# Coarser semaphore counts in the projection front end, and a deeper PSUM line pipeline between TensorE and ScalarE in the edge-sum phase

A Trainium2 kernel in raw Bass, reviewed for correctness before it was run.

## The reference

~~~python
import numpy as np
import jax
import jax.numpy as jnp
def _softmax(x, axis=-1):
    return jax.nn.softmax(x, axis=axis)
def _gelu(x):
    return jax.nn.gelu(x, approximate=True)
def _silu(x):
    return jax.nn.silu(x)
def _sigmoid(x):
    return jax.nn.sigmoid(x)
def _layernorm(x, axis=-1, eps=1e-05):
    m = jnp.mean(x, axis=axis, keepdims=True)
    v = jnp.var(x, axis=axis, keepdims=True)
    return (x - m) / jnp.sqrt(v + eps)
def _scatter_add(tgt, idx, src, axis=0):
    return tgt.at[idx].add(src)
def _segment_sum(src, seg, n):
    return jax.ops.segment_sum(src, seg, n)
kernel_name = 'mk_gnn_preln_d1_gnn_r64_4a9130'
def setup_inputs(seed: int=0):
    np.random.seed(seed)
    _w = jnp.asarray
    def _rec_inputs():
        import jax
        import jax.numpy as jnp
        _gk = jax.random.key(seed)
        x = -0.0003713 + 1 * jax.random.normal(jax.random.fold_in(_gk, 1), (50000, 256), jnp.float32)
        src = jax.random.randint(jax.random.fold_in(_gk, 2), (12500,), 0, 50000, jnp.int32)
        dst = jnp.minimum((50000 * jax.random.uniform(jax.random.fold_in(_gk, 3), (12500,)) ** 2.0).astype(jnp.int32), 49999)
        _o = jnp.argsort(dst, stable=True)
        src = src[_o]
        dst = dst[_o]
        edge_type_2 = jax.random.randint(jax.random.fold_in(_gk, 12), (12500,), 0, 2, jnp.int32)
        edge_weight = jax.random.uniform(jax.random.fold_in(_gk, 13), (12500,), jnp.float32, 0.0, 0.999999)
        return (x, src, dst, edge_type_2, edge_weight)
    x, src, dst, edge_type_2, edge_weight = _rec_inputs()
    def _L0_gnn_setup():
        import jax, jax.numpy as jnp
        import numpy as np
        N, E = (50000, 12500)
        IN_CH, H, C = (256, 8, 32)
        HID = H * C
        T = 2
        FFN = 4 * HID
        EPS = 1e-05
        def _layernorm(h, g, b):
            mu = jnp.mean(h, axis=-1, keepdims=True)
            var = jnp.mean(jnp.square(h - mu), axis=-1, keepdims=True)
            return (h - mu) * jax.lax.rsqrt(var + EPS) * g + b
        def _gat_forward(x, edge_index, edge_type, edge_weight, W_src, W_dst, att_src, att_dst, bias, ln1_g, ln1_b, ln2_g, ln2_b, ffn_W1, ffn_b1, ffn_W2, ffn_b2):
            n = x.shape[0]
            loop = jnp.arange(n, dtype=edge_index.dtype)
            src = jnp.concatenate([edge_index[0], loop])
            dst = jnp.concatenate([edge_index[1], loop])
            etype = jnp.concatenate([edge_type, jnp.zeros((n,), edge_type.dtype)])
            ew = jnp.concatenate([edge_weight, jnp.ones((n,), edge_weight.dtype)])
            x_src = (x @ W_src.T).reshape(n, H, C)
            x_dst = (x @ W_dst.T).reshape(n, H, C)
            xs_j = x_src[src]
            xd_i = x_dst[dst]
            a_s = att_src[etype]
            a_d = att_dst[etype]
            alpha = jnp.sum(xs_j * a_s, axis=-1) + jnp.sum(xd_i * a_d, axis=-1)
            alpha = jnp.where(alpha >= 0, alpha, 0.2 * alpha)
            m = jax.lax.stop_gradient(jax.ops.segment_max(alpha, dst, num_segments=n))
            a = jnp.exp(alpha - m[dst])
            denom = jax.ops.segment_sum(a, dst, num_segments=n)
            a = a / denom[dst]
            a = a * ew[:, None]
            msg = xs_j * a[:, :, None]
            out = jax.ops.segment_sum(msg, dst, num_segments=n)
            out = out.reshape(n, H * C) + bias
            h = _layernorm(out + x, ln1_g, ln1_b)
            ff = jax.nn.gelu(h @ ffn_W1.T + ffn_b1, approximate=False) @ ffn_W2.T + ffn_b2
            return _layernorm(h + ff, ln2_g, ln2_b)
        key = jax.random.key(seed)
        ks = jax.random.split(key, 16)
        s_in = 1.0 / np.sqrt(IN_CH)
        s_h = 1.0 / np.sqrt(HID)
        return {'x': jax.random.normal(ks[0], (N, IN_CH), jnp.float32), 'edge_index': jax.random.randint(ks[1], (2, E), 0, N, jnp.int32), 'edge_type': jax.random.randint(ks[2], (E,), 0, T, jnp.int32), 'edge_weight': jax.random.uniform(ks[3], (E,), jnp.float32), 'W_src': jax.random.normal(ks[4], (H * C, IN_CH), jnp.float32) * s_in, 'W_dst': jax.random.normal(ks[5], (H * C, IN_CH), jnp.float32) * s_in, 'att_src': jax.random.normal(ks[6], (T, H, C), jnp.float32) * (1.0 / np.sqrt(C)), 'att_dst': jax.random.normal(ks[7], (T, H, C), jnp.float32) * (1.0 / np.sqrt(C)), 'bias': jnp.zeros((HID,), jnp.float32), 'ln1_g': jnp.ones((HID,), jnp.float32), 'ln1_b': jnp.zeros((HID,), jnp.float32), 'ln2_g': jnp.ones((HID,), jnp.float32), 'ln2_b': jnp.zeros((HID,), jnp.float32), 'ffn_W1': jax.random.normal(ks[8], (FFN, HID), jnp.float32) * s_h, 'ffn_b1': jnp.zeros((FFN,), jnp.float32), 'ffn_W2': jax.random.normal(ks[9], (HID, FFN), jnp.float32) * (1.0 / np.sqrt(FFN)), 'ffn_b2': jnp.zeros((HID,), jnp.float32)}
    _L0_gnn_all = _L0_gnn_setup()
    _L0_gnn_in = {k: v for k, v in _L0_gnn_all.items() if k in ('W_src', 'W_dst', 'att_src', 'att_dst', 'bias', 'ln1_g', 'ln1_b', 'ln2_g', 'ln2_b', 'ffn_W1', 'ffn_b1', 'ffn_W2', 'ffn_b2')}
    del _L0_gnn_all
    return {'x': x, 'src': src, 'dst': dst, 'edge_type_2': edge_type_2, 'edge_weight': edge_weight, 'L0_gnn_W_src': _L0_gnn_in['W_src'], 'L0_gnn_W_dst': _L0_gnn_in['W_dst'], 'L0_gnn_att_src': _L0_gnn_in['att_src'], 'L0_gnn_att_dst': _L0_gnn_in['att_dst'], 'L0_gnn_bias': _L0_gnn_in['bias'], 'L0_gnn_ln1_g': _L0_gnn_in['ln1_g'], 'L0_gnn_ln1_b': _L0_gnn_in['ln1_b'], 'L0_gnn_ln2_g': _L0_gnn_in['ln2_g'], 'L0_gnn_ln2_b': _L0_gnn_in['ln2_b'], 'L0_gnn_ffn_W1': _L0_gnn_in['ffn_W1'], 'L0_gnn_ffn_b1': _L0_gnn_in['ffn_b1'], 'L0_gnn_ffn_W2': _L0_gnn_in['ffn_W2'], 'L0_gnn_ffn_b2': _L0_gnn_in['ffn_b2']}
def reference(x, src, dst, edge_type_2, edge_weight, L0_gnn_W_src, L0_gnn_W_dst, L0_gnn_att_src, L0_gnn_att_dst, L0_gnn_bias, L0_gnn_ln1_g, L0_gnn_ln1_b, L0_gnn_ln2_g, L0_gnn_ln2_b, L0_gnn_ffn_W1, L0_gnn_ffn_b1, L0_gnn_ffn_W2, L0_gnn_ffn_b2):
    import jax
    import jax.numpy as jnp
    def _L0_gnn_ref(x, edge_index, edge_type, edge_weight, W_src, W_dst, att_src, att_dst, bias, ln1_g, ln1_b, ln2_g, ln2_b, ffn_W1, ffn_b1, ffn_W2, ffn_b2):
        import jax, jax.numpy as jnp
        import numpy as np
        N, E = (50000, 12500)
        IN_CH, H, C = (256, 8, 32)
        HID = H * C
        T = 2
        FFN = 4 * HID
        EPS = 1e-05
        def _layernorm(h, g, b):
            mu = jnp.mean(h, axis=-1, keepdims=True)
            var = jnp.mean(jnp.square(h - mu), axis=-1, keepdims=True)
            return (h - mu) * jax.lax.rsqrt(var + EPS) * g + b
        def _gat_forward(x, edge_index, edge_type, edge_weight, W_src, W_dst, att_src, att_dst, bias, ln1_g, ln1_b, ln2_g, ln2_b, ffn_W1, ffn_b1, ffn_W2, ffn_b2):
            n = x.shape[0]
            loop = jnp.arange(n, dtype=edge_index.dtype)
            src = jnp.concatenate([edge_index[0], loop])
            dst = jnp.concatenate([edge_index[1], loop])
            etype = jnp.concatenate([edge_type, jnp.zeros((n,), edge_type.dtype)])
            ew = jnp.concatenate([edge_weight, jnp.ones((n,), edge_weight.dtype)])
            x_src = (x @ W_src.T).reshape(n, H, C)
            x_dst = (x @ W_dst.T).reshape(n, H, C)
            xs_j = x_src[src]
            xd_i = x_dst[dst]
            a_s = att_src[etype]
            a_d = att_dst[etype]
            alpha = jnp.sum(xs_j * a_s, axis=-1) + jnp.sum(xd_i * a_d, axis=-1)
            alpha = jnp.where(alpha >= 0, alpha, 0.2 * alpha)
            m = jax.lax.stop_gradient(jax.ops.segment_max(alpha, dst, num_segments=n))
            a = jnp.exp(alpha - m[dst])
            denom = jax.ops.segment_sum(a, dst, num_segments=n)
            a = a / denom[dst]
            a = a * ew[:, None]
            msg = xs_j * a[:, :, None]
            out = jax.ops.segment_sum(msg, dst, num_segments=n)
            out = out.reshape(n, H * C) + bias
            h = _layernorm(out + x, ln1_g, ln1_b)
            ff = jax.nn.gelu(h @ ffn_W1.T + ffn_b1, approximate=False) @ ffn_W2.T + ffn_b2
            return _layernorm(h + ff, ln2_g, ln2_b)
        return _gat_forward(x, edge_index, edge_type, edge_weight, W_src, W_dst, att_src, att_dst, bias, ln1_g, ln1_b, ln2_g, ln2_b, ffn_W1, ffn_b1, ffn_W2, ffn_b2)
    edge_index = jnp.stack([src, dst])
    h = jnp.maximum(_layernorm(x, axis=-1), 0.0)
    x = x + _L0_gnn_ref(h, edge_index, edge_type_2, edge_weight, L0_gnn_W_src, L0_gnn_W_dst, L0_gnn_att_src, L0_gnn_att_dst, L0_gnn_bias, L0_gnn_ln1_g, L0_gnn_ln1_b, L0_gnn_ln2_g, L0_gnn_ln2_b, L0_gnn_ffn_W1, L0_gnn_ffn_b1, L0_gnn_ffn_W2, L0_gnn_ffn_b2)
    return x
_drawn_inputs = setup_inputs
def setup_inputs(seed=0):
    import zlib
    import numpy as np
    out = dict(_drawn_inputs(seed))
    spreads = {'L0_gnn_bias': (0.0, 0.1),
     'L0_gnn_ln1_g': (1.0, 0.2),
     'L0_gnn_ln1_b': (0.0, 0.1),
     'L0_gnn_ln2_g': (1.0, 0.2),
     'L0_gnn_ln2_b': (0.0, 0.1),
     'L0_gnn_ffn_b1': (0.0, 0.1),
     'L0_gnn_ffn_b2': (0.0, 0.1)}
    factors = {}
    for name, (base, spread) in spreads.items():
        noise = np.random.default_rng([zlib.crc32(name.encode()), seed]).standard_normal(out[name].shape)
        drawn = base * np.exp(spread * noise) if base else spread * noise
        out[name] = jnp.asarray(drawn.astype(out[name].dtype))
    for name, factor in factors.items():
        out[name] = (out[name] * factor).astype(out[name].dtype)
    return out
~~~

## The kernel before

This version passed the check below.

Parts that the change does not touch are left out, as marked.

~~~python
from contextlib import ExitStack
import numpy as np
import concourse.bass as bass
from concourse import mybir
F32 = mybir.dt.float32
F32R = mybir.dt.float32r
I32 = mybir.dt.int32
ALU = mybir.AluOpType
ACT = mybir.ActivationFunctionType
AX = mybir.AxisListType.X
P = 128
TG = 4
GR = TG * P
HEADS = 8
BLOCKS = P // HEADS
EPS = 1e-5
BIG = 1e30
NODES = 50000
class Step:
    def __init__(self, k, off, turn=2):
        self.k, self.off, self.turn = k, off, turn
    def __add__(self, d):
# ... lines 23 to 43 left out
AB = 4
LAG = 2
XB = 4
RB = 4
MB = 4
SB = 20
SBN = 6
RO = 4
ENDS_KEPT = 4
SPLITS = 9
NB = 4
TURN_AT = (1, 8)
PLACE_AT = range(4, 49, 3)
RSTD_AT = (len(PLACE_AT) + 8, len(PLACE_AT) + 18, len(PLACE_AT) + 58)
STATS2_AT = 12
RELU2_AT = 26
def steps(eng, body, first, last, lo, hi, turn=2):
    for s in range(first, lo):
        body(Step(0, s, turn))
# ... lines 63 to 68 left out
def build(nc, x, ends_cols, next_cols, type_cols, weight_cols, dst_line, w_src_t, w_dst_t,
          att_src, att_dst, bias, g1, b1, g2, b2, g1_cols, b1_cols, w1_t, ffn_b1_cols, w2_t, ffn_b2, out):
    NROWS, D = x.shape
    NT = NODES // P + 1
    NG = (NT + TG - 1) // TG
    NR = NT * P
    NCH = next_cols.shape[1]
    EP = NCH * P
    BW = EP // BLOCKS
    NPAIR = NCH // 2
    C = D // HEADS
    KC = D // P
    F = w1_t.shape[1]
    MF = F // P
    SC = 2 * HEADS
    WV = D + 2 * SC
    EMPTY = EP
    SQ = 32
    QS = P // SQ
    NQ = GR // SQ
    assert D == KC * P and NODES < NR <= NROWS and NCH % 2 == 0 and NCH < P and EP % BLOCKS == 0 and NPAIR > max(RELU2_AT, PLACE_AT[-1]) and NCH > RSTD_AT[2] and D == 2 * P and QS * KC * SQ == D
    sums = nc.dram_tensor("sums", (EP + P, D), F32, kind="Internal").ap()
    row_of = [nc.dram_tensor(f"row_of_{i}", (NROWS + P, 1), I32, kind="Internal").ap() for i in range(RB)]
    msgs = nc.dram_tensor("msgs", (EP, D), F32, kind="Internal").ap()
    line = nc.dram_tensor("line", (EP + 2, 1), I32, kind="Internal").ap()
    s_src = nc.dram_tensor("s_src", (EP, 1), I32, kind="Internal").ap()
    s_type = nc.dram_tensor("s_type", (EP, 1), I32, kind="Internal").ap()
    s_weight = nc.dram_tensor("s_weight", (EP, 1), I32, kind="Internal").ap()
    h_rows = [nc.dram_tensor(f"h_rows_{i}", (GR, D), F32, kind="Internal").ap() for i in range(2)]
    z_rows = [nc.dram_tensor(f"z_rows_{i}", (GR, D), F32, kind="Internal").ap() for i in range(2)]
# ... lines 99 to 101 left out
    with ExitStack() as ctx:
        def sb(name, shape, dt=F32):
            return ctx.enter_context(nc.sbuf_tensor(name, shape, dt))
        def sem(name):
            return ctx.enter_context(nc.semaphore(name))
# ... lines 107 to 131 left out
        ARENA = 23552
# ... lines 133 to 189 left out
        edge_p, own_p = prob[:, 0:HEADS, :], prob[:, HEADS:2 * HEADS, :]
        distance, eq = part([4, P]), part([4, P])
        msg_soon = part([2 * SBN, D])
        used[0] = edges_end
# ... lines 194 to 221 left out
        def pb(name):
            return ctx.enter_context(nc.psum_tensor(name, [P, 2, 512], F32))
        ps_t, ps_x, ps_f, ps_a = pb("ps_t"), pb("ps_x"), pb("ps_f"), pb("ps_a")
        (weights_in, rows_in, cols_in, consts, setup_step, hidden_in, hidden_pe, hidden_made, proj_hi_ready, weights_split, line_in,
         flag_sum, flag_pe, flag_done, all_in, num_ready, rank_step, ranked, moved_copied, sorted_out, sorted_in, in_order,
         cols_ready, rows_cleared, empty_set, empty_stored, stat_step, x_stats, x_root, x_pow, x_rstd, x_scaled,
         h_ready, xt_turned, xt_hi, xt_lo, xs_done, xs_out, msg_made, alpha_ready, alpha_turned, alpha_copied, line_ch_in, bounds_step, bounds_turned, mask_step, masks_made,
         scan_step, ends_ready, ends_turned, carry_ready, carry_turned, diff_ready, exp_ready, sums_ready, sums_carried, coef_ready, coef_turned, coef_out,
         vals_ready, line_turned, distance_made, eq_ready, agg_done, rec_made, fix_in, fix_step, fix_pe, fix_made, fix_stored, target_ready, target_step, node_rows_set,
         sp_gate, pool_gate, dve_gate, node_rows_in,
         n_stats, n_prepared, n_pow, n_scaled, nh_ready, nt_turned, nt_hi, nt_lo, lifted,
# ... lines 233 to 238 left out
         cols_ready rows_cleared empty_set empty_stored stat_step x_stats x_root x_pow x_rstd x_scaled
         h_ready xt_turned xt_hi xt_lo xs_done xs_out msg_made alpha_ready alpha_turned alpha_copied line_ch_in bounds_step bounds_turned mask_step masks_made
         scan_step ends_ready ends_turned carry_ready carry_turned diff_ready exp_ready sums_ready sums_carried coef_ready coef_turned coef_out
         vals_ready line_turned distance_made eq_ready agg_done rec_made fix_in fix_step fix_pe fix_made fix_stored target_ready target_step node_rows_set
         sp_gate pool_gate dve_gate node_rows_in
         n_stats n_prepared n_pow n_scaled nh_ready nt_turned nt_hi nt_lo lifted
# ... lines 245 to 254 left out
        rows_stored = [sem(f"rows_stored_{i}") for i in range(RB)]
        gathered = [sem(f"gathered_{i}") for i in range(XB)]
        msg_loaded = [sem(f"msg_loaded_{i}") for i in range(SB // 2)]
        def wide(a, dims):
            return a.to_broadcast(dims)
        def records_stored(eng):
            for i in range(RO):
                eng.wait_ge(agg_stored[i], 16 * ((NPAIR + RO - 1 - i) // RO))
        def loaded(j):
            b = j.off % SB
            return msg_soon[:, 2 * b:2 * b + 2, :] if b < SBN else msg_late[:, 2 * (b - SBN):2 * (b - SBN) + 2, :]
        def load_ends(eng, c):
            to = 2 * (NPAIR - ENDS_KEPT)
            eng.dma_start(fix_ends[c:to:2, :, :], sums[0:EP].rearrange("(j p c) d -> c j p d", p=P, c=2)[c][0:NPAIR - ENDS_KEPT, 0:P:P - 1, :]).then_inc(fix_in, 16)
        def by_quarter(a):
            return a.rearrange("p (q b f) -> p q b f", q=QS, b=KC)
        def by_half(a):
            return a.rearrange("p (b q f) -> p q b f", q=QS, b=KC)
        def acc(i):
            return ps_a if i.par == 0 else ps_t
        def tiles(g):
            return min(TG, NT - TG * g.n)
        def node_buf(g):
            return (g.off + NPAIR) % NB
        def front_stats(eng, f):
            wait_count(eng, x_stats, TG * f.n)
            for t in range(TG):
                eng.bn_stats(stat[:, t, :], xb[:, f.off % XB, t, :]).then_inc(stat_step, 1)
            eng.wait_ge(stat_step, TG * f.n + TG)
            eng.sem_inc(dve_gate, 1)
            for t in range(TG):
                eng.bn_aggr(mv[:, f.off % 4, t, :], stat[:, t, :]).then_inc(x_stats, 1)
        def front_slots(q):
            return min(2, NPAIR - 2 * q), slice(2 * (q % 2), 2 * (q % 2) + min(2, NPAIR - 2 * q))
        def front_root(eng, q):
            pairs, at = front_slots(q)
            eng.wait_ge(x_stats, TG * (2 * q + pairs))
            eng.activation(root[:, at, :], mv[:, at, :, 1], ACT.Sqrt, bias=eps[:, :], scale=1.0).then_inc(x_root, 1)
        def front_rstd(eng, q):
            pairs, at = front_slots(q)
            eng.wait_ge(x_root, q + 1)
            wait_count(eng, h_ready, TG * (2 * q - 2))
            eng.reciprocal(root[:, at, :], root[:, at, :]).then_inc(x_pow, 1)
            eng.wait_ge(x_pow, 3 * q + 1)
            eng.scalar_tensor_tensor(out=rstd[:, at, :], in0=root[:, at, :], scalar=-0.5, in1=root[:, at, :],
                                     op0=ALU.mult, op1=ALU.mult).then_inc(x_pow, 1)
            eng.wait_ge(x_pow, 3 * q + 2)
            eng.scalar_tensor_tensor(out=newton[:, at, :], in0=mv[:, at, :, 1], scalar=EPS, in1=rstd[:, at, :],
                                     op0=ALU.add, op1=ALU.mult).then_inc(x_pow, 1)
            eng.wait_ge(x_pow, 3 * q + 3)
            eng.scalar_tensor_tensor(out=rstd[:, at, :], in0=newton[:, at, :], scalar=1.5, in1=root[:, at, :],
                                     op0=ALU.add, op1=ALU.mult).then_inc(x_rstd, 1)
            eng.wait_ge(x_rstd, q + 1)
            eng.scalar_tensor_tensor(out=shift[:, at, :], in0=mv[:, at, :, 0], scalar=-1.0, in1=rstd[:, at, :],
                                     op0=ALU.mult, op1=ALU.mult).then_inc(x_scaled, 1)
        def front_relu(eng, f):
            eng.wait_ge(x_scaled, f.n // 2 + 1)
            wait_count(eng, xt_turned, KC * (f.n - 1))
            for t in range(TG):
                eng.activation(h[:, f.par, t, :], xb[:, f.off % XB, t, :], ACT.Relu,
                               bias=shift[:, f.off % 4, t:t + 1], scale=rstd[:, f.off % 4, t:t + 1]).then_inc(h_ready, 1)
        def front_turn(eng, f):
            eng.wait_ge(h_ready, TG * f.n + TG)
            wait_count(eng, xt_lo, KC * f.n)
            for k in range(KC):
                for t in range(TG):
                    ins = eng.transpose(ps_t[:, k, t * P:(t + 1) * P], h[:, f.par, t, k * P:(k + 1) * P],
                                        ident[:, :])
                ins.then_inc(xt_turned, 1)
        def front_hi(eng, f):
            wait_count(eng, xs_done, TG * (f.n - 1))
            for k in range(KC):
                eng.wait_ge(xt_turned, KC * f.n + k + 1)
                eng.copy(zt[0][:, f.par, k, :], ps_t[:, k, :]).then_inc(xt_hi, 1)
        def front_lo(eng, f):
            wait_count(eng, xs_done, TG * (f.n - 1))
            for k in range(KC):
                eng.wait_ge(xt_hi, KC * f.n + k + 1)
                eng.tensor_tensor(zt[1][:, f.par, k, :], ps_t[:, k, :], zt[0][:, f.par, k, :].bitcast(F32),
                                  ALU.subtract).then_inc(xt_lo, 1)
        def front_project(eng, f, t, c1):
            if t == 0:
                eng.wait_ge(xt_lo, KC * f.n + KC)
            if t < 2:
                wait_count(eng, xs_out, 2 * (f.n - 1) + 1)
                to = ps_x[:, t, 0:c1]
            else:
                wait_count(eng, msg_made, 2 * (f.n - 2) + t - 1)
                wait_count(eng, xs_out, 2 * (f.n - 1))
                to = (ps_f if f.par == 0 else ps_a)[:, t - 2, 0:c1]
            n = 0
            for k in range(KC):
                for a, b in ((0, 0), (0, 1), (1, 0)):
                    ins = eng.matmul(to, zt[a][:, f.par, k, t * P:(t + 1) * P],
                                     proj[b][:, k, 0:c1], start=(n == 0), stop=(n == 3 * KC - 1))
                    n += 1
            ins.then_inc(xs_done, 1)
        PAIR_LOOP = (NPAIR, NPAIR, XB)
        SUM_LOOP = (NPAIR, NPAIR, SB)
        NODE_LOOP = (NG, NG, 4)
        block = ctx.enter_context(nc.Block())
        @block.sync
        def _(sp):
            sp.dma_start(edge_ends.rearrange("p c o -> p (c o)"), ends_cols).then_inc(cols_in, 16)
            sp.dma_start(next_i, next_cols).then_inc(cols_in, 16)
            sp.dma_start(type_i, type_cols).then_inc(cols_in, 16)
            sp.dma_start(ew, weight_cols).then_inc(cols_in, 16)
            sp.dma_start(line_row, dst_line).then_inc(line_in, 16)
            def quarter(q):
                return slice(SQ * q, SQ * q + SQ)
            def rows_of(a, q):
                return a.rearrange("(q b f) n -> q f b n", q=QS, b=KC)[q]
            def cols_of(a, q):
                return a.rearrange("o (q b f) -> q f (b o)", q=QS, b=KC)[q]
            for q in range(QS):
# ... lines 370 to 376 left out
            for n, a in enumerate((bias, g1, b1, g2, b2, ffn_b2)):
                sp.dma_start(rows[:, n, :], a.to_broadcast([P, D])).then_inc(rows_in, 16)
            sp.wait_ge(line_in, 16)
            sp.wait_ge(in_order, 1)
            sp.dma_start(line_ch[0:NCH, :], bass.AP(line.tensor, 0, [[P, NCH], [1, P + 2]])).then_inc(line_ch_in, 16)
            sp.wait_ge(empty_set, 1)
            sp.wait_ge(rows_in, 16 * (7 + 2 * QS))
# ... lines 384 to 394 left out
            def pair(j):
# ... lines 396 to 398 left out
                sp.dma_start(msgs.rearrange("(j p c) d -> j p c d", p=P, c=2)[j.n],
                             msg_out[:, j.off % MB, :, :]).then_inc(msg_stored[j.off % MB], 16)
                g = j.n - (NPAIR - NB - 2)
                if 0 <= g < NB:
                    load_nodes(Step(0, g, 4))
            steps(sp, pair, 0, NPAIR, *PAIR_LOOP)
            def load_pair(j):
                if not j.exists(NPAIR):
                    return
                b = j.off % SB
                if j.n < SBN:
                    sp.wait_ge(msg_stored[j.n % MB], 16 * (j.n // MB + 1))
# ... lines 411 to 415 left out
                sp.dma_start(loaded(j), msgs.rearrange("(j p c) d -> j p c d", p=P, c=2)[j.n]).then_inc(msg_loaded[b // 2], 16)
            def sum_pair(j):
                load_pair(j + SB - 1)
                if not j.exists(NPAIR):
                    return
                b = 2 * (j.off % RO)
                if j.n == NPAIR - 1:
                    for k in range(NPAIR - ENDS_KEPT - RO, NPAIR - ENDS_KEPT):
# ... lines 424 to 430 left out
                sp.dma_start(sums[0:EP].rearrange("(j p c) d -> j p c d", p=P, c=2)[j.n],
                             rec_out[:, b:b + 2, :]).then_inc(agg_stored[j.off % RO], 16)
            steps(sp, sum_pair, 1 - SB, NPAIR, *SUM_LOOP)
            def quarters(n, tile, rows_n, stored_n, landed, turned, to):
                wait_count(sp, landed, 64 * (n - 1))
# ... lines 436 to 440 left out
            def nodes(i):
# ... lines 442 to 450 left out
                if o.exists(NG):
                    sp.wait_ge(out_ready, o.n + 1)
                    sp.dma_start(out_tiles[:, bass.ds(TG * o.n, tiles(o)), :], ob[:, o.par, 0:tiles(o), :]).then_inc(stored[o.par], 16)
            steps(sp, nodes, -1, NG + 1, *NODE_LOOP)
            sp.wait_ge(stored[0], 16 * ((NG + 1) // 2))
            if NG > 1:
                sp.wait_ge(stored[1], 16 * (NG // 2))
        @block.gpsimd
        def _(pool):
            pool.memset(ident[:, :], 0.0).then_inc(consts, 1)
            pool.memset(ones[:, :], 1.0).then_inc(consts, 1)
            pool.memset(eps[:, :], EPS).then_inc(consts, 1)
# ... lines 463 to 481 left out
            with pool.If(disorder > 0):
                pool.wait_ge(weights_split, 2 * KC)
                pool.dma_start(all_dst, line_row[0:1, 1:EP + 1].to_broadcast([P, EP])).then_inc(all_in, 16)
                pool.iota(all_num, pattern=[[1, BW]], base=0, channel_multiplier=0).then_inc(num_ready, 1)
                pool.wait_ge(ranked, 2)
# ... lines 487 to 503 left out
            def gather(j):
# ... lines 505 to 507 left out
                for t in range(TG):
                    wait_count(pool, h_ready, TG * (j.n - XB) + t + 1)
                    at = edge_ends[:, 2 * j.n + t % 2, 1 - t // 2:2 - t // 2]
                    pool.indirect_dma_start(xb[:, b, t, :], None, x,
                                            bass.IndirectOffsetOnAxis(ap=at, axis=0)).then_inc(gathered[b], 16)
            def place(c):
                if c.n in RSTD_AT:
# ... lines 515 to 533 left out
            pool.wait_ge(in_order, 1)
            steps(pool, pair, 0, NPAIR, *PAIR_LOOP)
            steps(pool, place, len(PLACE_AT), NCH, NCH, NCH, RB)
            for i in range(RB):
                pool.wait_ge(rows_stored[i], 16 * ((NCH + RB - 1 - i) // RB))
# ... lines 539 to 541 left out
            def gather_records(g):
# ... lines 543 to 545 left out
                for t in range(tiles(g)):
                    at = node_rows[:, TG * g.n + t:TG * g.n + t + 1]
                    pool.indirect_dma_start(rec[:, g.par, t, :], None, sums,
                                            bass.IndirectOffsetOnAxis(ap=at, axis=0)).then_inc(rec_in[g.par], 16)
            def first_rstd(n):
                pool.wait_ge(y_prepared, 2 * n.n + 2)
# ... lines 552 to 558 left out
            def input_residual(n):
                b = node_buf(n)
                pool.wait_ge(x_in[b], 16 * (n.before(NB) + 1))
                wait_count(pool, out_ready, n.n - NB + 1)
                pool.tensor_tensor(x_res[:, n.off % NB], xb[:, b, :, :], wide(rows[:, 4:5, :], [P, TG, D]), ALU.add).then_inc(x_res_ready, 1)
            def first_residual(n):
                pool.wait_ge(z_ready, n.n + 1)
# ... lines 566 to 612 left out
            for g in range(2):
                gather_records(Step(0, g, 4))
            steps(pool, nodes, -1, NG + 1, *NODE_LOOP)
        @block.scalar
        def _(act):
            act.dma_start(w_src, w_src_t.rearrange("(k p) n -> p k n", p=P)).then_inc(weights_in, 16)
            act.dma_start(w_dst, w_dst_t.rearrange("(k p) n -> p k n", p=P)).then_inc(weights_in, 16)
            for n, a in enumerate((att_src[0:1], att_src[1:2], att_dst[0:1], att_dst[1:2])):
                act.dma_start(att[:, n, :], a.to_broadcast([P, D])).then_inc(weights_in, 16)
            act.wait_ge(consts, 13)
            act.wait_ge(weights_in, 16 * 6)
# ... lines 624 to 626 left out
                act.wait_ge(setup_step, 8 * k + 8)
                act.copy(proj[0][:, k, D:WV], proj_f[:, k, :]).then_inc(proj_hi_ready, 1)
            def ffn_hi():
                act.wait_ge(setup_step, 16 + KC + 1 + D // SQ)
                for k in range(KC):
                    act.copy(lift[0][:, k, :], w_lift[:, k, :]).then_inc(proj_hi_ready, 1)
                for k in range(KC):
                    act.copy(ffn1[0][:, k, :], w1[:, k, :]).then_inc(proj_hi_ready, 1)
                act.copy(ffn2[0][:, :, :], w2).then_inc(proj_hi_ready, 1)
            def pair(j):
                src = ps_f if j.par == 0 else ps_a
                if (j + 1).exists(NPAIR):
                    front_hi(act, j + 1)
                if (j + 3).exists(NPAIR):
                    front_relu(act, j + 3)
                if j.n % 2 == 0 and (j + 4).exists(NPAIR):
                    front_root(act, j.n // 2 + 2)
                if j.exists(NPAIR):
                    act.wait_ge(xs_done, TG * j.n + 2)
                    wait_count(act, msg_made, 2 * (j.n - 1))
                    act.copy(base[:, 2 * j.par:2 * j.par + 2, :], ps_x[:, :, 0:D])
                    act.copy(dst_sc[:, 2 * j.n:2 * j.n + 2, :], ps_x[:, :, D:WV]).then_inc(xs_out, 1)
                    act.wait_ge(xs_done, TG * j.n + TG)
                    act.copy(src_sc[:, 2 * j.n:2 * j.n + 2, :], src[:, :, D:D + SC]).then_inc(xs_out, 1)
                if j.n == 2:
                    ffn_hi()
            steps(act, pair, -4, NPAIR, *PAIR_LOOP)
            def input_relu(a):
                act.wait_ge(n_scaled, a.n + 1)
                wait_count(act, nt_turned, KC * min(a.n - 1, 2))
                wait_count(act, h_stored, 16 * (a.n - 3))
                for t in range(TG):
                    to, of = h[:, a.par, t, :], xb[:, node_buf(a), t, :]
                    act.activation(by_half(to) if a.n < 2 else to, by_quarter(of) if a.n < 2 else of, ACT.Relu,
                                   bias=n_shift[:, a.par, t:t + 1], scale=n_rstd[:, a.par, t:t + 1]).then_inc(nh_ready, 1)
            act.wait_ge(alpha_turned, 1)
            act.copy(cand[0:NCH], ps_t[0:NCH, :, :].rearrange("p k (q e) -> p (k q) e", q=4)).then_inc(alpha_copied, 1)
            for g in range(2):
                input_relu(Step(0, g, 4))
            act.wait_ge(diff_ready, 2)
            act.activation(prob[0:NCH], prob[0:NCH], ACT.Exp).then_inc(exp_ready, 1)
            act.activation(unread[:, :], ones[:, :], ACT.Gelu)
            def equals(j):
                act.wait_ge(line_turned, j.n + 1)
                wait_count(act, agg_done, j.n - 1)
                two = slice(2 * j.par, 2 * j.par + 2)
                for q in range(2):
                    act.activation(distance[:, 2 * j.par + q, :], ps_f[:, j.par, q * P:(q + 1) * P], ACT.Abs,
                                   bias=minus_dst[:, 2 * j.n + q:2 * j.n + q + 1], scale=1.0).then_inc(distance_made, 1)
                act.wait_ge(distance_made, 2 * j.n + 2)
                act.activation(eq[:, two, :], distance[:, two, :], ACT.Relu, bias=ones[:, :], scale=-1.0).then_inc(eq_ready, 1)
            def gelu(i, m):
                n = MF * i.n + m
                act.wait_ge(f_done, n + 1)
                wait_count(act, act_used, n + 1 - AB)
                act.activation(act_hi[:, m % AB, :], ps_f[:, m % 2, :], ACT.Gelu, bias=hidden_bias[:, m:m + 1]).then_inc(act_hi_ready, 1)
                act.activation(ps_f[:, m % 2, :], ps_f[:, m % 2, :], ACT.Gelu, bias=hidden_bias[:, m:m + 1]).then_inc(act_f_ready, 1)
            def input_hi(a):
                wait_count(act, lifted, TG * a.n)
                if a.n >= 2:
                    act.wait_ge(h_turned, a.n - 1)
                    act.copy(xt[0][:, :, :], h_t).then_inc(nt_hi, KC)
                    return
                for k in range(KC):
                    act.wait_ge(nt_turned, KC * a.n + k + 1)
                    act.copy(xt[0][:, k, :], ps_t[:, k, :]).then_inc(nt_hi, 1)
# ... lines 693 to 711 left out
            def nodes(i):
# ... lines 713 to 719 left out
                for m in range(MF):
# ... lines 721 to 728 left out
                    gelu(i, m)
            def sum_pair(j):
                equals(j)
                if j.n - 1 in TURN_AT:
# ... lines 733 to 735 left out
            act.wait_ge(masks_made, 1)
            steps(act, sum_pair, 0, NPAIR, *SUM_LOOP)
            steps(act, nodes, -1, NG, *NODE_LOOP)
        @block.vector
        def _(dve):
# ... lines 741 to 763 left out
            def ffn_scale():
# ... lines 765 to 768 left out
                for q in range(QS):
                    for k in range(KC):
                        p, c = slice(SQ * q, SQ * q + SQ), SQ * (KC * q + k)
                        dve.tensor_tensor(w_lift[p, k, c:c + SQ], w_lift[p, k, c:c + SQ], ident[p, p], ALU.add).then_inc(setup_step, 1)
            def ffn_lo():
                dve.wait_ge(proj_hi_ready, 4 * KC + 1)
# ... lines 775 to 778 left out
                dve.tensor_tensor(ffn2[1][:, :, :], w2, ffn2[0][:, :, :].bitcast(F32), ALU.subtract).then_inc(weights_split, 1)
            link(dve.tensor_copy(dst_f[:, 1:NCH + 1], dst_i), flag_sum, 4)
            disorder = dve.value_load(flag_i[0:1, 0:1], min_val=0, max_val=EP)
            with dve.If(disorder > 0):
# ... lines 783 to 785 left out
                with dve.Fori(0, NCH) as c:
                    ops = 3 * BLOCKS + 1
                    mine, num = dst_f[:, bass.ds(c + 1, 1)], number_f[:, bass.ds(c, 1)]
                    for q in range(BLOCKS):
                        at = slice(q * BW, (q + 1) * BW)
# ... lines 791 to 802 left out
            dve.wait_ge(in_order, 1)
            dve.tensor_copy(dst_f[:, 1:NCH + 1], dst_i).then_inc(target_step, 1)
            dve.tensor_copy(type_1, type_i).then_inc(target_step, 1)
            dve.tensor_tensor(last, dst_i, next_i, ALU.not_equal).then_inc(target_step, 1)
# ... lines 807 to 812 left out
            def message(j):
                src = ps_f if j.par == 0 else ps_a
                wait_count(dve, msg_stored[j.off % MB], 16 * j.before(MB))
                dve.wait_ge(xs_out, 2 * j.n + 2)
                for q in range(2):
# ... lines 818 to 832 left out
            def pair(j):
# ... lines 834 to 837 left out
                if (j + 5).exists(NPAIR):
                    dve.wait_ge(gathered[(j + 5).off % XB], 64 * ((j + 5).before(XB) + 1))
                    front_stats(dve, j + 5)
                if j.n == -4:
# ... lines 842 to 873 left out
            C = slice(0, NCH)
# ... lines 875 to 953 left out
            C = slice(0, NCH)
# ... lines 955 to 966 left out
            dve.wait_ge(ends_turned, 1)
            dve.tensor_tensor(gin_new[0:HEADS, 0:NCH - 1], ps_f[0:HEADS, 0, 1:NCH], starts_here[0:HEADS, 1:NCH], ALU.add).then_inc(scan_step, 1)
            dve.tensor_tensor(fin_new[0:HEADS, 1:NCH], ps_f[0:HEADS, 0, P:P + NCH - 1], starts_here[0:HEADS, 1:NCH], ALU.add).then_inc(scan_step, 1)
            ticks[0] += 2
            dve.wait_ge(scan_step, ticks[0])
# ... lines 972 to 1010 left out
            def record(j):
                dve.wait_ge(agg_done, j.n + 1)
                wait_count(dve, agg_stored[j.off % RO], 16 * j.before(RO))
                dve.tensor_tensor(rec_out[:, 2 * (j.off % RO):2 * (j.off % RO) + 2, :], ps_a[:, j.par, :].rearrange("p (c d) -> p c d", c=2),
                                  wide(rows[:, 0:1, :], [P, 2, D]), ALU.add).then_inc(rec_made, 1)
            def sum_pair(j):
                if j.exists(NPAIR):
                    weigh(j)
# ... lines 1019 to 1084 left out
            def finish(o):
# ... lines 1086 to 1089 left out
                for t in range(TG):
                    ins = dve.scalar_tensor_tensor(out=ob[:, o.par, t, :], in0=u[:, t, :], scalar=u_rstd[:, t:t + 1],
                                                   in1=x_res[:, o.off % NB, t, :], op0=ALU.mult, op1=ALU.add)
                ins.then_inc(out_ready, 1)
            def act_rest(i, m):
                n = MF * i.n + m
                dve.wait_ge(act_f_ready, n + 1)
                wait_count(dve, act_used, n + 1 - AB)
                dve.tensor_tensor(act_lo[:, m % AB, :], ps_f[:, m % 2, :], act_hi[:, m % AB, :].bitcast(F32),
                                  ALU.subtract).then_inc(act_lo_ready, 1)
            def nodes(i):
# ... lines 1101 to 1139 left out
                if on:
                    act_rest(i, 7)
            steps(dve, sum_pair, 0, NPAIR + 1, *SUM_LOOP)
            dve.wait_ge(node_rows_in, 16 * RB)
            for i in range(RB - 1):
# ... lines 1145 to 1148 left out
            dve.tensor_tensor(fix_rec[C], ps_a[C, 0, 0:D], fix_ends[C, 0, :], ALU.add).then_inc(fix_made, 1)
            steps(dve, nodes, -1, NG + 1, *NODE_LOOP)
        @block.tensor
        def _(pe):
# ... lines 1153 to 1169 left out
            pe.wait_ge(bounds_step, 1)
            for n, at in enumerate((1, P, 0)):
                ins = pe.transpose(ps_x[:, 0, n * NCH:(n + 1) * NCH], line_f[0:NCH, at:at + 1].to_broadcast([NCH, P]), ident[0:NCH, 0:NCH])
            ins.then_inc(bounds_turned, 1)
            pe.wait_ge(weights_split, 2 * KC)
            pe.wait_ge(bounds_step, 2)
            steps(pe, pair, -1, NPAIR, *PAIR_LOOP)
            pe.wait_ge(alpha_ready, 1)
            pe.wait_ge(xt_lo, KC * NPAIR)
            for of, to in ((alpha, ps_t), (own, ps_x)):
                for hd in range(HEADS):
                    ins = pe.transpose(to[0:NCH, hd // 4, (hd % 4) * P:(hd % 4 + 1) * P], of[:, :, hd], ident[:, :])
                ins.then_inc(alpha_turned, 1)
            pe.wait_ge(msg_made, 2 * NPAIR)
            pe.wait_ge(ends_ready, 1)
            pe.transpose(ps_f[0:HEADS, 0, 0:NCH], scan_b[0:NCH, :, 0], ident[0:NCH, 0:NCH])
            pe.transpose(ps_f[0:HEADS, 0, P:P + NCH], scan_b[0:NCH, :, P - 1], ident[0:NCH, 0:NCH]).then_inc(ends_turned, 1)
            pe.wait_ge(carry_ready, 2)
            pe.transpose(ps_f[0:NCH, 1, 0:HEADS], fin[0:HEADS, :], ident[0:HEADS, 0:HEADS])
            pe.transpose(ps_f[0:NCH, 1, HEADS:2 * HEADS], gin[0:HEADS, :], ident[0:HEADS, 0:HEADS]).then_inc(carry_turned, 1)
            pe.wait_ge(sums_ready, 1)
            pe.matmul(ps_f[0:NCH, 0, 0:HEADS], up[0:NCH, :], scan_b[0:NCH, :, P - 1], start=True, stop=True, skip_group_check=True)
            pe.matmul(ps_f[0:NCH, 0, HEADS:2 * HEADS], down[0:NCH, :], scan_b[0:NCH, :, 0], start=True, stop=True, skip_group_check=True).then_inc(sums_carried, 1)
            pe.wait_ge(coef_ready, 1)
            for k in range(2):
                for q in range(4):
                    ins = pe.transpose(ps_t[:, k, q * P:q * P + NCH], edge_p[0:NCH, 4 * k + q, :], ident[0:NCH, 0:NCH])
                ins.then_inc(coef_turned, 1)
            def line(j):
                wait_count(pe, distance_made, 2 * (j.n - 1))
                for q in range(2):
                    at = 2 * j.n + q + 1
                    ins = pe.transpose(ps_f[:, j.par, q * P:(q + 1) * P], dst_f[:, at:at + 1].to_broadcast([P, P]), ident[:, :])
                ins.then_inc(line_turned, 1)
            def sum_pair(j):
                if (j + 1).exists(NPAIR):
                    line(j + 1)
                if j.exists(NPAIR):
                    pe.wait_ge(eq_ready, j.n + 1)
                    pe.wait_ge(vals_ready, j.n + 1)
                    wait_count(pe, rec_made, j.n - 1)
                    for q in range(2):
                        ins = pe.matmul(ps_a[:, j.par, q * D:(q + 1) * D], eq[:, 2 * j.par + q, :], loaded(j)[:, q, :],
                                        start=True, stop=True, skip_group_check=True)
                    ins.then_inc(agg_done, 1)
                if j.n in TURN_AT:
                    turn_input(Step(0, TURN_AT.index(j.n), 4))
                if j.n == TURN_AT[0] + 3:
                    for t in range(TG):
                        lift_tile(Step(0, 0, 4), t)
            def ffn1_piece(i, m):
                n = MF * i.n + m
                if m == 0:
                    pe.wait_ge(zt_lo, KC * i.n + KC)
                wait_count(pe, act_lo_ready, n - 1)
                j, cols = 0, P * tiles(i)
                for k in range(KC):
                    for a, b in ((0, 0), (0, 1), (1, 0)):
                        ins = pe.matmul(ps_f[:, m % 2, 0:cols], ffn1[a][:, k, m * P:(m + 1) * P], zt[b][:, i.par, k, 0:cols],
                                        start=(j == 0), stop=(j == 3 * KC - 1))
                        j += 1
# ... lines 1231 to 1244 left out
            def turn_input(a):
                pe.wait_ge(nh_ready, TG * a.n + TG)
                wait_count(pe, zt_lo, KC * (a.n - 1))
                for k in range(KC):
                    for t in range(TG):
                        ins = pe.transpose(ps_t[:, k, t * P:(t + 1) * P], h[:, a.par, t, k * P:(k + 1) * P], ident[:, :])
                    ins.then_inc(nt_turned, 1)
            def lift_tile(a, t):
# ... lines 1253 to 1266 left out
            def turn_z(n, front):
                pe.wait_ge(z_ready, n.n + 1)
                pe.wait_ge(nt_lo, KC * (n + front).n + KC)
                for k in range(KC):
                    for t in range(TG):
                        ins = pe.transpose(ps_t[:, k, t * P:(t + 1) * P], z[:, t, k * P:(k + 1) * P], ident[:, :])
                    ins.then_inc(zt_turned, 1)
            def nodes(i):
                o, n, a = i - 1, i + 1, i + 2
                back, on, norm, front = o.exists(NG), i.exists(NG), n.exists(NG), a.exists(NG)
                for m in range(MF):
                    if on:
                        ffn1_piece(i, m)
                    if m == 4 and norm and not on:
                        turn_z(n, front)
                    if m == 2 and front and not on:
                        for t in range(TG):
                            lift_tile(a, t)
                    if m < LAG and back:
                        ffn2_piece(o, MF - LAG + m)
                    if m >= LAG and on:
                        ffn2_piece(i, m - LAG)
                    if m in (5, 6) and front and on:
                        lift_tile(a, 2 * m - 10)
                        lift_tile(a, 2 * m - 9)
            pe.wait_ge(weights_split, SPLITS)
            steps(pe, sum_pair, -1, NPAIR, *SUM_LOOP)
            pe.wait_ge(fix_step, 1)
            pe.wait_ge(rec_made, NPAIR)
            pe.matmul(ps_a[0:NCH, 0, 0:D], up[0:NCH, :], fix_ends[0:NCH, 1, :], start=True, stop=True).then_inc(fix_pe, 1)
            steps(pe, nodes, -1, NG + 1, *NODE_LOOP)
def kernel(x, src, dst, edge_type_2, edge_weight, L0_gnn_W_src, L0_gnn_W_dst, L0_gnn_att_src, L0_gnn_att_dst,
           L0_gnn_bias, L0_gnn_ln1_g, L0_gnn_ln1_b, L0_gnn_ln2_g, L0_gnn_ln2_b, L0_gnn_ffn_W1, L0_gnn_ffn_b1,
           L0_gnn_ffn_W2, L0_gnn_ffn_b2):
    import concourse.bacc as bacc
    from concourse.bass_utils import run_bass_kernel_spmd
    a = {k: np.asarray(v) for k, v in dict(locals()).items()
         if k not in ("bacc", "run_bass_kernel_spmd")}
    n, d = a["x"].shape
    e = a["src"].shape[0]
    rows = -(-(n + 1) // GR) * GR
    ch = -(-e // (2 * P)) * 2
    ep = ch * P
    def padded(v, fill):
        return np.concatenate([v, np.full(ep - e, fill, v.dtype)])
# ... lines 1312 to 1339 left out
    args = {k: nc.dram_tensor(f"in_{k}", v.shape, mybir.dt.from_np(v.dtype), kind="ExternalInput").ap()
            for k, v in put.items()}
    out = nc.dram_tensor("out_0", (rows, d), F32, kind="ExternalOutput").ap()
# ... lines 1343 to 1346 left out
~~~

## The change

The change cuts semaphore traffic on TensorE. `xt_turned` now rises once per pair and `xs_done` twice per pair, with every visible wait rescaled to match. In the edge-sum phase the destination-line transposes run two pairs ahead instead of one, using four slots in `ps_f` (two banks, two halves each) chosen by `line_at`. Most `line_turned` increments and waits go away, because `agg_done` already shows that the needed line has been transposed.

~~~diff
--- before.py
+++ after.py
@@ -269,8 +269,11 @@
         def by_quarter(a):
             return a.rearrange("p (q b f) -> p q b f", q=QS, b=KC)
         def by_half(a):
             return a.rearrange("p (b q f) -> p q b f", q=QS, b=KC)
+        def line_at(j, q):
+            at = (j.off // 2 % 2) * 2 * P + q * P
+            return ps_f[:, j.par, at:at + P]
         def acc(i):
             return ps_a if i.par == 0 else ps_t
         def tiles(g):
             return min(TG, NT - TG * g.n)
@@ -308,9 +311,9 @@
             eng.scalar_tensor_tensor(out=shift[:, at, :], in0=mv[:, at, :, 0], scalar=-1.0, in1=rstd[:, at, :],
                                      op0=ALU.mult, op1=ALU.mult).then_inc(x_scaled, 1)
         def front_relu(eng, f):
             eng.wait_ge(x_scaled, f.n // 2 + 1)
-            wait_count(eng, xt_turned, KC * (f.n - 1))
+            wait_count(eng, xt_turned, f.n - 1)
             for t in range(TG):
                 eng.activation(h[:, f.par, t, :], xb[:, f.off % XB, t, :], ACT.Relu,
                                bias=shift[:, f.off % 4, t:t + 1], scale=rstd[:, f.off % 4, t:t + 1]).then_inc(h_ready, 1)
         def front_turn(eng, f):
@@ -319,16 +322,16 @@
             for k in range(KC):
                 for t in range(TG):
                     ins = eng.transpose(ps_t[:, k, t * P:(t + 1) * P], h[:, f.par, t, k * P:(k + 1) * P],
                                         ident[:, :])
-                ins.then_inc(xt_turned, 1)
+            ins.then_inc(xt_turned, 1)
         def front_hi(eng, f):
-            wait_count(eng, xs_done, TG * (f.n - 1))
+            wait_count(eng, xs_done, 2 * (f.n - 1))
+            eng.wait_ge(xt_turned, f.n + 1)
             for k in range(KC):
-                eng.wait_ge(xt_turned, KC * f.n + k + 1)
                 eng.copy(zt[0][:, f.par, k, :], ps_t[:, k, :]).then_inc(xt_hi, 1)
         def front_lo(eng, f):
-            wait_count(eng, xs_done, TG * (f.n - 1))
+            wait_count(eng, xs_done, 2 * (f.n - 1))
             for k in range(KC):
                 eng.wait_ge(xt_hi, KC * f.n + k + 1)
                 eng.tensor_tensor(zt[1][:, f.par, k, :], ps_t[:, k, :], zt[0][:, f.par, k, :].bitcast(F32),
                                   ALU.subtract).then_inc(xt_lo, 1)
@@ -347,9 +350,10 @@
                 for a, b in ((0, 0), (0, 1), (1, 0)):
                     ins = eng.matmul(to, zt[a][:, f.par, k, t * P:(t + 1) * P],
                                      proj[b][:, k, 0:c1], start=(n == 0), stop=(n == 3 * KC - 1))
                     n += 1
-            ins.then_inc(xs_done, 1)
+            if t % 2 == 1:
+                ins.then_inc(xs_done, 1)
         PAIR_LOOP = (NPAIR, NPAIR, XB)
         SUM_LOOP = (NPAIR, NPAIR, SB)
         NODE_LOOP = (NG, NG, 4)
         block = ctx.enter_context(nc.Block())
@@ -641,13 +645,13 @@
                     front_relu(act, j + 3)
                 if j.n % 2 == 0 and (j + 4).exists(NPAIR):
                     front_root(act, j.n // 2 + 2)
                 if j.exists(NPAIR):
-                    act.wait_ge(xs_done, TG * j.n + 2)
+                    act.wait_ge(xs_done, 2 * j.n + 1)
                     wait_count(act, msg_made, 2 * (j.n - 1))
                     act.copy(base[:, 2 * j.par:2 * j.par + 2, :], ps_x[:, :, 0:D])
                     act.copy(dst_sc[:, 2 * j.n:2 * j.n + 2, :], ps_x[:, :, D:WV]).then_inc(xs_out, 1)
-                    act.wait_ge(xs_done, TG * j.n + TG)
+                    act.wait_ge(xs_done, 2 * j.n + 2)
                     act.copy(src_sc[:, 2 * j.n:2 * j.n + 2, :], src[:, :, D:D + SC]).then_inc(xs_out, 1)
                 if j.n == 2:
                     ffn_hi()
             steps(act, pair, -4, NPAIR, *PAIR_LOOP)
@@ -666,13 +670,14 @@
             act.wait_ge(diff_ready, 2)
             act.activation(prob[0:NCH], prob[0:NCH], ACT.Exp).then_inc(exp_ready, 1)
             act.activation(unread[:, :], ones[:, :], ACT.Gelu)
             def equals(j):
-                act.wait_ge(line_turned, j.n + 1)
+                if j.n < 2:
+                    act.wait_ge(line_turned, 1)
                 wait_count(act, agg_done, j.n - 1)
                 two = slice(2 * j.par, 2 * j.par + 2)
                 for q in range(2):
-                    act.activation(distance[:, 2 * j.par + q, :], ps_f[:, j.par, q * P:(q + 1) * P], ACT.Abs,
+                    act.activation(distance[:, 2 * j.par + q, :], line_at(j, q), ACT.Abs,
                                    bias=minus_dst[:, 2 * j.n + q:2 * j.n + q + 1], scale=1.0).then_inc(distance_made, 1)
                 act.wait_ge(distance_made, 2 * j.n + 2)
                 act.activation(eq[:, two, :], distance[:, two, :], ACT.Relu, bias=ones[:, :], scale=-1.0).then_inc(eq_ready, 1)
             def gelu(i, m):
@@ -1195,16 +1200,17 @@
                 for q in range(4):
                     ins = pe.transpose(ps_t[:, k, q * P:q * P + NCH], edge_p[0:NCH, 4 * k + q, :], ident[0:NCH, 0:NCH])
                 ins.then_inc(coef_turned, 1)
             def line(j):
-                wait_count(pe, distance_made, 2 * (j.n - 1))
+                wait_count(pe, distance_made, 2 * (j.n - 3))
                 for q in range(2):
                     at = 2 * j.n + q + 1
-                    ins = pe.transpose(ps_f[:, j.par, q * P:(q + 1) * P], dst_f[:, at:at + 1].to_broadcast([P, P]), ident[:, :])
-                ins.then_inc(line_turned, 1)
+                    ins = pe.transpose(line_at(j, q), dst_f[:, at:at + 1].to_broadcast([P, P]), ident[:, :])
+                if j.n == 1:
+                    ins.then_inc(line_turned, 1)
             def sum_pair(j):
-                if (j + 1).exists(NPAIR):
-                    line(j + 1)
+                if (j + 2).exists(NPAIR):
+                    line(j + 2)
                 if j.exists(NPAIR):
                     pe.wait_ge(eq_ready, j.n + 1)
                     pe.wait_ge(vals_ready, j.n + 1)
                     wait_count(pe, rec_made, j.n - 1)
@@ -1289,9 +1295,9 @@
                     if m in (5, 6) and front and on:
                         lift_tile(a, 2 * m - 10)
                         lift_tile(a, 2 * m - 9)
             pe.wait_ge(weights_split, SPLITS)
-            steps(pe, sum_pair, -1, NPAIR, *SUM_LOOP)
+            steps(pe, sum_pair, -2, NPAIR, *SUM_LOOP)
             pe.wait_ge(fix_step, 1)
             pe.wait_ge(rec_made, NPAIR)
             pe.matmul(ps_a[0:NCH, 0, 0:D], up[0:NCH, :], fix_ends[0:NCH, 1, :], start=True, stop=True).then_inc(fix_pe, 1)
             steps(pe, nodes, -1, NG + 1, *NODE_LOOP)
~~~

## The check

The check is the build for the chip, then a run in the instruction-level simulator with its race detector on. The run must end, and the outputs must be finite and agree with the reference within bounds. The ways it can end:

A. it passes
B. a data race: two accesses to the same memory (SBUF, PSUM or DRAM) that nothing orders, a PSUM bank conflict among them
C. a semaphore race: a wait that different increments can meet, or an increment or clear that is not ordered with a wait and can change what the wait sees
D. deadlock or hang: instructions wait on each other for ever, whether the build finds the cycle, the simulator stops, or the run times out
E. NaN or inf turns up in an output or on the way
F. wrong values: finite, but they differ from the reference by more than the check allows
G. a read of memory that was never written or still holds another tile's data, or an access out of bounds
H. the build refuses the kernel: no space, an operand or instruction that the hardware rules do not allow, or a check of the builder such as low-precision accumulation
I. the chip stops the program with an error

## The review, before the run

**`ps_f` in the sum phase (least trusted).** `line_at(j, q)` returns `ps_f[:, j.par, at:at + P]` with `at = (j.off // 2 % 2) * 2 * P + q * P`. The slots by pair are:
- 0: bank 0, columns 0–255
- 1: bank 1, columns 0–255
- 2: bank 0, columns 256–511
- 3: bank 1, columns 256–511
- 4: back to slot 0

By address the reuse is sound. `line(j)` waits for `distance_made` at 2*(j-3), so `equals(j-4)`, the last reader of the same columns, has finished.

By bank it is not. `line(j)` and `equals(j-2)` use the same bank on all 128 partitions. The old wait, 2*(j-1), covered `equals(j-2)`; the new one does not.

Other orderings do not close the gap:
- Before `line(j)`, TensorE has run `sum_pair(j-3)`, whose `pe.wait_ge(eq_ready, j.n + 1)` proves only `equals(j-3)`.
- `vals_ready` and `rec_made` come from VectorE and do not stand for ScalarE's read of pair j-2.
- In the other direction, `equals(j-2)` waits for `agg_done` at j-3, which shows that line j-2 is written. It says nothing about line j.

Smallest case: `line(1)` raises `line_turned`, and `equals(0)` starts reading bank 0, columns 0–255. TensorE goes straight into `sum_pair(0)` and issues `line(2)` into bank 0, columns 256–511. Its wait count is 2*(2-3) = -2, so it waits for nothing. `equals(0)` and `line(2)` are unordered.

The pattern repeats in steady state. After `eq_ready` for pair j-3, ScalarE enters `equals(j-2)` while TensorE runs the matmul of j-3 and then `line(j)`. The two are likely to overlap in time as well.

The Trainium skill's PSUM page says a TensorE write and a ScalarE access to one bank and 32-partition quadrant at once collide even at disjoint columns, and must be ordered by bank. The visible earlier code follows that rule: `ps_a[:, j.par]`, the `ps_f[:, m % 2]` FFN pieces and `ps_x` all wait for the bank's previous reader.

**Line data reaching ScalarE.** Safe. For j >= 2, `agg_done >= j-1` follows the matmul of j-2, and `line(j)` is issued before that matmul on TensorE. For j = 0 and 1, `line_turned` rises at `line(1)`, which also covers `line(0)`.

**Start and end of the sum loop.** Starting at -2 issues lines 0 and 1, then line 2 in step 0. No line is skipped or doubled. `SUM_LOOP` has lo = hi = NPAIR, so steps are static, and `j.n < 2` and `j.off // 2` are plain integers. The FFN's reuse of `ps_f` follows the final `eq_ready` wait.

**Deadlock.** `line(j)` needs `equals(j-4)`, which needs `agg_done` at j-5. Those matmuls lie earlier in TensorE's stream, so no cycle forms.

**`xt_turned`.** One increment per `front_turn`. `front_relu` waits f.n-1, so turn f-2, the last reader of `h[:, f.par]`, is done. `front_hi` waits f.n+1 and therefore sees both `ps_t` banks. `front_turn` still waits for `xt_lo` at KC*f.n before overwriting `ps_t`.

**`xs_done`.** Increments at t = 1 and t = 3 give 2j+1 and 2j+2, matching ScalarE's two waits. `front_hi` and `front_lo` wait 2*(f.n-1), so pairs through f-2 have finished reading `zt`. TensorE completes in issue order, so t = 0 is covered by t = 1. A stale wait in an omitted line would hang; nothing shown suggests one.

**`eq` and `distance`.** The `agg_done` wait at j-1 still protects `eq`. `distance_made` still orders the two ScalarE steps.

**Numerics and build.** Operands, dtypes and shapes are unchanged. Each 128-column slot ends by column 512. The half-bank columns are written before they are read.

The remaining doubt is whether the detector counts disjoint columns of one bank as a conflict.

Chances: A 0.16, B 0.75, C 0.02, D 0.03, E 0.005, F 0.015, G 0.005, H 0.005, I 0.01.

Forecast: B

## The result

The version failed with a data race.

~~~text
PsumBankConflict: PSUM bank conflict (core 0): Activation READ(ps_f) and the earlier PE WRITE(ps_f) both use PSUM bank 4, partitions 0-31, and nothing orders them: the earlier instruction is PE instruction #1624 and engine Activation is only synchronized with PE instructions through #1622. Two engines may not access one 2048-byte PSUM bank within the same 32-partition quadrant at the same time, reads included and whether or not their bytes overlap (here partitions 0-127 on PE and 0-127 on Activation): the bank is one single-ported RAM per partition and the hardware does not arbitrate. On trn2 the NEFF runs to completion and NRT reports TRAINIUM_NC_ERROR_TYPE_PSUM_COLLISION (NRT_EXEC_COMPLETED_WITH_ERR, code 1004), a colliding read can return corrupted data and a colliding Activation or DVE write is mostly dropped; measured for every pairing of a PE write, an Activation read or write and a DVE read or write in one block, clean across quadrants and across banks. Order the two with a semaphore wait, or put them on different banks. (neuron-cc's scheduler fences such pairs, in a pass concourse does not run; Tile serializes the accesses to each PSUM bank.)
Prior Instruction I-27932 :  PE Matmult out=[dt.float32@ps_f_set+384:[[1024, 128], [1, 128]]] in=[dt.float32@ident_set:[[128, 128], [1, 128]], dt.float32@arena_set+790:[[23552, 128], [0, 128]]] start_tensor_calc=True stop_tensor_calc=True is_transpose=True tile_size=(128, 128) tile_position=(0, 0) 
Current Instruction I-8776 : ACT Activation wait:S[line_turned]>=1 out=[dt.float32@arena_set+19325:[[23552, 128], [1, 128]]] in=[dt.float32@ps_f_set:[[1024, 128], [1, 128]], dt.float32@arena_set+3979:[[23552, 128], [1, 1]], 1, 0] func=ActivationFunctionType.Abs  update:S[distance_made]++1
~~~

## The repair

A later version passed the same check. Against the failing version:

~~~diff
--- before.py
+++ after.py
@@ -264,21 +264,18 @@
             b = j.off % SB
             return msg_soon[:, 2 * b:2 * b + 2, :] if b < SBN else msg_late[:, 2 * (b - SBN):2 * (b - SBN) + 2, :]
         def load_ends(eng, c):
             to = 2 * (NPAIR - ENDS_KEPT)
             eng.dma_start(fix_ends[c:to:2, :, :], sums[0:EP].rearrange("(j p c) d -> c j p d", p=P, c=2)[c][0:NPAIR - ENDS_KEPT, 0:P:P - 1, :]).then_inc(fix_in, 16)
         def by_quarter(a):
             return a.rearrange("p (q b f) -> p q b f", q=QS, b=KC)
         def by_half(a):
             return a.rearrange("p (b q f) -> p q b f", q=QS, b=KC)
-        def line_at(j, q):
-            at = (j.off // 2 % 2) * 2 * P + q * P
-            return ps_f[:, j.par, at:at + P]
         def acc(i):
             return ps_a if i.par == 0 else ps_t
         def tiles(g):
             return min(TG, NT - TG * g.n)
         def node_buf(g):
             return (g.off + NPAIR) % NB
         def front_stats(eng, f):
             wait_count(eng, x_stats, TG * f.n)
             for t in range(TG):
@@ -670,19 +667,19 @@
             act.wait_ge(diff_ready, 2)
             act.activation(prob[0:NCH], prob[0:NCH], ACT.Exp).then_inc(exp_ready, 1)
             act.activation(unread[:, :], ones[:, :], ACT.Gelu)
             def equals(j):
                 if j.n < 2:
                     act.wait_ge(line_turned, 1)
                 wait_count(act, agg_done, j.n - 1)
                 two = slice(2 * j.par, 2 * j.par + 2)
                 for q in range(2):
-                    act.activation(distance[:, 2 * j.par + q, :], line_at(j, q), ACT.Abs,
+                    act.activation(distance[:, 2 * j.par + q, :], ps_f[:, j.par, q * P:(q + 1) * P], ACT.Abs,
                                    bias=minus_dst[:, 2 * j.n + q:2 * j.n + q + 1], scale=1.0).then_inc(distance_made, 1)
                 act.wait_ge(distance_made, 2 * j.n + 2)
                 act.activation(eq[:, two, :], distance[:, two, :], ACT.Relu, bias=ones[:, :], scale=-1.0).then_inc(eq_ready, 1)
             def gelu(i, m):
                 n = MF * i.n + m
                 act.wait_ge(f_done, n + 1)
                 wait_count(act, act_used, n + 1 - AB)
                 act.activation(act_hi[:, m % AB, :], ps_f[:, m % 2, :], ACT.Gelu, bias=hidden_bias[:, m:m + 1]).then_inc(act_hi_ready, 1)
                 act.activation(ps_f[:, m % 2, :], ps_f[:, m % 2, :], ACT.Gelu, bias=hidden_bias[:, m:m + 1]).then_inc(act_f_ready, 1)
@@ -1195,29 +1192,30 @@
             pe.wait_ge(sums_ready, 1)
             pe.matmul(ps_f[0:NCH, 0, 0:HEADS], up[0:NCH, :], scan_b[0:NCH, :, P - 1], start=True, stop=True, skip_group_check=True)
             pe.matmul(ps_f[0:NCH, 0, HEADS:2 * HEADS], down[0:NCH, :], scan_b[0:NCH, :, 0], start=True, stop=True, skip_group_check=True).then_inc(sums_carried, 1)
             pe.wait_ge(coef_ready, 1)
             for k in range(2):
                 for q in range(4):
                     ins = pe.transpose(ps_t[:, k, q * P:q * P + NCH], edge_p[0:NCH, 4 * k + q, :], ident[0:NCH, 0:NCH])
                 ins.then_inc(coef_turned, 1)
             def line(j):
-                wait_count(pe, distance_made, 2 * (j.n - 3))
+                wait_count(pe, distance_made, 2 * (j.n - 1))
                 for q in range(2):
                     at = 2 * j.n + q + 1
-                    ins = pe.transpose(line_at(j, q), dst_f[:, at:at + 1].to_broadcast([P, P]), ident[:, :])
+                    ins = pe.transpose(ps_f[:, j.par, q * P:(q + 1) * P], dst_f[:, at:at + 1].to_broadcast([P, P]), ident[:, :])
                 if j.n == 1:
                     ins.then_inc(line_turned, 1)
             def sum_pair(j):
+                if j.exists(NPAIR):
+                    pe.wait_ge(eq_ready, j.n + 1)
                 if (j + 2).exists(NPAIR):
                     line(j + 2)
                 if j.exists(NPAIR):
-                    pe.wait_ge(eq_ready, j.n + 1)
                     pe.wait_ge(vals_ready, j.n + 1)
                     wait_count(pe, rec_made, j.n - 1)
                     for q in range(2):
                         ins = pe.matmul(ps_a[:, j.par, q * D:(q + 1) * D], eq[:, 2 * j.par + q, :], loaded(j)[:, q, :],
                                         start=True, stop=True, skip_group_check=True)
                     ins.then_inc(agg_done, 1)
                 if j.n in TURN_AT:
                     turn_input(Step(0, TURN_AT.index(j.n), 4))
                 if j.n == TURN_AT[0] + 3:
~~~

## Which parts matter

Each of these was run through the same check:

- only the part of the repair at lines 679 to 679 (from `act.activation(distance[:, 2 * j.par + q, :], line_at(j, q), ACT.Abs,`) of the failing version: failed with a data race, as before
- only the part of the repair at lines 1204 to 1207 (from `wait_count(pe, distance_made, 2 * (j.n - 3))`) of the failing version: read memory that it had not written, or went out of bounds ("RuntimeError: Attempt to read data for psum tensor ps_f (id: 3) accessed memory that's partially uninitialized")
- only the part of the repair at lines 1211 to 1211 (from `if (j + 2).exists(NPAIR):`) of the failing version: passed the check
- only the part of the repair at lines 1214 to 1214 (from `pe.wait_ge(eq_ready, j.n + 1)`) of the failing version: failed with a data race, as before

## Why

**The fault.** `line_at` puts four line slots into two banks: bank `j.par`, with the half chosen by `j.off // 2 % 2`. The write guard was loosened to match that address reuse: `wait_count(pe, distance_made, 2 * (j.n - 3))` covers reads through `equals(j-4)`. But `line(j)` shares its bank with `equals(j-2)`, and nothing orders that pair. In `sum_pair`, `line(j + 2)` also stands before `pe.wait_ge(eq_ready, j.n + 1)`, so the later wait cannot help.

**How the message comes about.** TensorE runs `steps(pe, sum_pair, -2, NPAIR, *SUM_LOOP)`. Step -2 issues `line(0)`, step -1 issues `line(1)`, and step 0 begins with `line(2)`. Each call is two transposes, and only the last one of `line(1)` raises `line_turned`.

The reported read waits `S[line_turned]>=1`, is an Abs, and starts at `ps_f_set` offset 0. Only pairs 0 and 1 wait on `line_turned`, and pair 1 reads the other bank. So this is `equals(0)`, q = 0.

ScalarE is synchronized with PE through #1622, which is the last transpose of `line(1)`. The two transposes of `line(2)` are then #1623 and #1624. #1624 writes at offset 384, which is 256 + 128: bank 0, upper half, q = 1.

`line(2)`'s guard is 2 * (2 - 3) = -2, so it asks for nothing. TensorE writes columns 384–511 of the bank while ScalarE may be reading columns 0–127. `ps_f` is the third two-bank tensor, which fits "PSUM bank 4".

The same gap lies between `equals(j-2)` and `line(j)` for every later pair, as far as the printed code shows. The tool stopped at the first.

**What removes it.** The part at line 1211 passed alone. It puts `pe.wait_ge(eq_ready, j.n + 1)` ahead of `line(j + 2)`.
- `eq_ready` rises only after ScalarE's `act.wait_ge(distance_made, 2 * j.n + 2)`, so both Abs reads of pair j are finished before that bank is written again.
- In the other direction, `equals(j+2)` waits for `agg_done` at j+1. That is the matmul of pair j, which TensorE issues after `line(j+2)`.

Both directions are now ordered by real semaphore values, so this is a cure and does not merely silence the check. `line_at` and the loose `distance_made` guard stayed in that run.

**What does not.**
- Line 1214 alone removes the later `eq_ready` wait, which is a duplicate once 1211 is in. It raced as before.
- Line 679 alone moves only ScalarE's read back to columns 0–255. It raced as before.
- Lines 1204–1207 alone restore the old guard and move only the writes back. Reads through `line_at` then reach upper halves that no line was written to, first for pair 2 by the arithmetic, and the run ended in a read of partially uninitialized `ps_f`.

Lines 679 and 1204–1207 belong together as a simplification. With the early `eq_ready` wait two slots suffice, so `line_at` serves no purpose.

The `xt_turned` and `xs_done` rescaling stays in the repaired version and has nothing to do with the failure. Neither has the rarer `line_turned` wait.

**Not settled.** Restoring only the count `2 * (j.n - 1)`, with `line_at` kept on both sides, should also order the pair: it waits for both Abs reads of `equals(j-2)`. Not run. The run of 1204–1207 does not decide this, because it stopped on the uninitialized read.

## On a chip

It would do harm whenever the two accesses coincide: the Trainium skill's PSUM page measures a TensorE write against a ScalarE read of one bank and quadrant, disjoint columns included, as a `PSUM_COLLISION` with status 1004 and mostly wrong data for the reader. Wrong line values would spoil the `eq` masks and so the edge sums. Whether the two streams overlap in time on a given run is not shown.

## The review in hindsight

The review was right, on the letter and on the place. What decided it was treating address reuse and bank reuse as two separate questions: "By address the reuse is sound", then "By bank it is not."

It then worked out the first trip: `line(1)` raises `line_turned`, `equals(0)` starts on bank 0, and `line(2)` has a wait count of -2. The tool reported that pair, with the read behind `line_turned` and the write at offset 384.

It also closed the side doors that could have hidden the ordering. It saw that the `eq_ready` wait passed before `line(j)` proves only `equals(j-3)`, and that the `agg_done` wait of `equals(j-2)` shows line j-2 written but says nothing about `line(j)`. The passing run of line 1211 shows that the `eq_ready` wait for pair j, put ahead of `line(j + 2)`, supplies the missing order.

Its remaining doubt, whether the detector takes disjoint columns of one bank to be a conflict, is answered by the message: "whether or not their bytes overlap". Its finding that the `xt_turned` and `xs_done` counts were sound is borne out, since they are unchanged in the versions that passed.

## What to carry to other kernels

When a PSUM buffer is deepened by splitting a bank into column slots, recheck each write against every other engine's accesses to that bank and quadrant, and not only against the last reader of the same columns. Extra slots in one bank do not let one engine fill a slot while another drains the other half: check that each such write and read are ordered one before the other, and check the same for any other bank used instead. When a wait is loosened to match a longer reuse distance, put the first few trips in as numbers. Where an existing semaphore already proves the read, as `eq_ready` did here, its wait must stand before the write it protects.
